# A change to a kernel

A Trainium2 kernel in raw Bass. Each change is traced through the code before it is run; then its result is given, and at the end why.

## The inputs

From the reference program:

~~~python
kernel_name = 'mk_xattn_seq_d4_seqx_r8_82c14f'
~~~

The reference program's inputs, by name, type and shape:

~~~text
x: float32 [32, 64, 128]
ctx_1024: float32 [32, 64, 128]
mask_BxSxS2_ik0: int32 [32, 64, 64]
mask_BxSxS2_if1: int32 [32, 64, 64]
mask_BxSxS_ik0: int32 [32, 64, 64]
mask_BxSxS2_ik1: int32 [32, 64, 64]
L0_xattn_sa_wq: float32 [128, 128]
L0_xattn_sa_bq: float32 [128]
L0_xattn_sa_wk: float32 [128, 128]
L0_xattn_sa_bk: float32 [128]
L0_xattn_sa_wv: float32 [128, 128]
L0_xattn_sa_bv: float32 [128]
L0_xattn_sa_wo: float32 [128, 128]
L0_xattn_sa_bo: float32 [128]
L0_xattn_ca_wq: float32 [128, 128]
L0_xattn_ca_bq: float32 [128]
L0_xattn_ca_wk: float32 [128, 128]
L0_xattn_ca_bk: float32 [128]
L0_xattn_ca_wv: float32 [128, 128]
L0_xattn_ca_bv: float32 [128]
L0_xattn_ca_wo: float32 [128, 128]
L0_xattn_ca_bo: float32 [128]
L0_xattn_ff_w1: float32 [128, 512]
L0_xattn_ff_b1: float32 [512]
L0_xattn_ff_w2: float32 [512, 128]
L0_xattn_ff_b2: float32 [128]
L0_xattn_ln1_g: float32 [128]
L0_xattn_ln1_b: float32 [128]
L0_xattn_ln2_g: float32 [128]
L0_xattn_ln2_b: float32 [128]
L0_xattn_ln3_g: float32 [128]
L0_xattn_ln3_b: float32 [128]
L1_xattn_norm1_w: float32 [128]
L1_xattn_norm2_w: float32 [128]
L1_xattn_norm3_w: float32 [128]
L1_xattn_sa_wq: float32 [128, 128]
L1_xattn_sa_wk: float32 [128, 128]
L1_xattn_sa_wv: float32 [128, 128]
L1_xattn_sa_wo: float32 [128, 128]
L1_xattn_ca_wq: float32 [128, 128]
L1_xattn_ca_wk: float32 [128, 128]
L1_xattn_ca_wv: float32 [128, 128]
L1_xattn_ca_wo: float32 [128, 128]
L1_xattn_gate_w: float32 [8, 128]
L1_xattn_exp_w1: float32 [8, 512, 128]
L1_xattn_exp_w2: float32 [8, 128, 512]
L1_xattn_sh_w1: float32 [512, 128]
L1_xattn_sh_w2: float32 [128, 512]
L2_xattn_Wq: float32 [128, 128]
L2_xattn_bq: float32 [128]
L2_xattn_Wk: float32 [128, 128]
L2_xattn_bk: float32 [128]
L2_xattn_Wv: float32 [128, 128]
L2_xattn_bv: float32 [128]
L2_xattn_Wo: float32 [128, 128]
L2_xattn_bo: float32 [128]
L2_xattn_ln_g: float32 [128]
L2_xattn_ln_b: float32 [128]
L3_xattn_W_q: float32 [128, 128]
L3_xattn_W_k: float32 [128, 128]
L3_xattn_W_v: float32 [128, 128]
L3_xattn_W_o: float32 [128, 128]
L3_xattn_w1: float32 [128, 128]
L3_xattn_b1: float32 [128]
L3_xattn_w2: float32 [128, 128]
L3_xattn_b2: float32 [128]
~~~

## The kernel

This version passes the check below. Parts that the changes do not touch are left out, as marked.

~~~python
from contextlib import ExitStack
import numpy as np
import concourse.bass as bass
from concourse import mybir
F32 = mybir.dt.float32
F32R = mybir.dt.float32r
BF16 = mybir.dt.bfloat16
I32 = mybir.dt.int32
U32 = mybir.dt.uint32
ACT = mybir.ActivationFunctionType
ALU = mybir.AluOpType
AX = mybir.AxisListType
B, S, D = 32, 64, 128
TOK = 2 * S
NP = B // 2
E, HID = 8, 512
HC = HID // 128
TILE = 512
NT = B * S // TILE
SUB = TILE // 128
EPS = 1e-5
NEG = -1e20
HEADS = [16, 16, 16, 16, 16, 8]
SELF = [True, False, True, False, False, False]
MASKED = [True, True, True, True, True, False]
POST = ["ln", "ln", "rms", "rms", "ln", "none"]
LN_BEFORE = [0, NP, 2 * NP, 2 * NP, 2 * NP, 3 * NP]
VECS = ["bq0", "bk0", "bq1", "bk1", "bq4", "bk4", "bv0", "bv1", "bv4",
        "g1", "b1", "g2", "b2", "n1", "n2", "n3", "gL2", "bL2", "ffb2", "l3b1", "l3b2"] + \
       [f"ffb1_{c}" for c in range(HC)]
VCOL = {name: n for n, name in enumerate(VECS)}
ROWS = ["g1", "b1", "g2", "b2", "g3", "b3", "gL2", "bL2", "bo0", "bo1", "bo4"]
ROW = {name: n for n, name in enumerate(ROWS)}
BIASED = {0: 0, 1: 1, 4: 2}
C_ID, C_G, C_J16, C_J8, C_IOTA, C_END = 0, 128, 132, 136, 138, 146
OFF_PROJ, OFF_V, OFF_SCORE, OFF_PV, OFF_OUT, OFF_XT = 0, 1, 2, 3, 4, 5
OFF_F = 6
OFF_FY, OFF_FN, OFF_FB = 7, 8, 9
OFF_R1, OFF_R2, OFF_RT = 6, 7, 9
OFF_L3, OFF_ST = 7, 8
FF, RO, LAST = 1, 3, 5
STEADY = [6, 10, 10, 10, 6, 8]
LAST_OFF = OFF_FB
class Pair:
    def __init__(self, phase, i, half, parity):
        self.phase, self.i, self.p = phase, i, parity
        self.n = i + NP * phase
        self.half = half + NP // 2 * phase
def run_slots(eng, phases, slot, before=(), after=()):
    def fixed(s):
        def at(off):
            m = s - off
            if not 0 <= m < len(phases) * NP:
                return None
            i = m % NP
            return Pair(phases[m // NP], i, i // 2, i % 2)
        return at
    before, after = dict(before), dict(after)
    for part, phase in enumerate(phases):
# ... lines 60 to 67 left out
                def at(off, h=h, u=u):
                    return Pair(phase, 2 * h + (u - off), h + (u - off) // 2, (u - off) % 2)
# ... lines 70 to 72 left out
GROUPS = [[0, 1, 2, 3], [4, 5]]
def build(nc, a, out_t):
    ctx = ExitStack()
    with ctx:
        def sb(name, shape, dt=F32):
            return ctx.enter_context(nc.sbuf_tensor(name, shape, dt))
        def sem(name):
            return ctx.enter_context(nc.semaphore(name))
        cst = sb("cst", [128, C_END])
        sel = sb("sel", [128, E, 128], F32R)
        idb = sb("idb", [128, 128], BF16)
        vec = sb("vec", [128, len(VECS)])
        rows = sb("rows", [128, len(ROWS), D])
        wat = sb("wat", [128, 6, 4, D])
        ffw1, ffw2 = sb("ffw1", [128, 1, HID]), sb("ffw2", [128, 1, HC, D])
        mow1_hi, mow1_lo, mow2_hi, mow2_lo = (sb(k, [128, 1 + E, HID], F32R)
                                              for k in ("mow1_hi", "mow1_lo", "mow2_hi", "mow2_lo"))
        stage_w = sb("stage_w", [128, 2, HID])
        l3w1, l3w2 = sb("l3w1", [128, 1, D]), sb("l3w2", [128, 1, 1, D])
        gatew = sb("gatew", [128, 128])
        ident, maskg = cst[:, C_ID:C_ID + 128], cst[:, C_G:C_G + 4]
        iota = cst[:, C_IOTA:C_IOTA + E]
        x_tok = sb("x_tok", [128, NP, D])
        x_t = sb("x_t", [128, NP * TOK])
        row_bias = sb("row_bias", [128, 3, D])
        half_neg = sb("half_neg", [128, 1])
        ones = sb("ones", [128, E])
        inv_h = sb("inv_h", [128, 2, 16])
        stage_x = sb("stage_x", [128, 2, TOK])
        stage_kv = sb("stage_kv", [128, 2, TOK])
        stage_m = sb("stage_m", [128, 2, S], I32)
        q_t, k_t = sb("q_t", [128, 2, TOK]), sb("k_t", [128, 2, TOK])
        q_by_g = sb("q_by_g", [128, 2, 4, TOK])
        k_by_j = sb("k_by_j", [128, 2, 4, TOK])
        prob = sb("prob", [128, 2, 16 * S])
        sel_raw = prob[0:2 * E, 1, :].rearrange("p (e t) -> p e t", e=E)
        v_16 = sb("v_16", [128, 2, 2, 8, 32])
        v_8 = sb("v_8", [128, 2, 2, 4, 32])
        neg_m = sb("neg_m", [128, 2, S], BF16)
        top = sb("top", [128, 2, 16])
        prob_t = sb("prob_t", [128, 2, 2, 512])
        total = sb("total", [128, 2, 16])
# ... lines 115 to 152 left out
        ps = ctx.enter_context(nc.psum_tensor("ps", [128, 8, 512], F32))
        B_PROJ, B_HEADS, B_OUT, B_F = 4, 5, 6, 7
        XT, FB, OUT, TURN = (slice(128 * n, 128 * n + 128) for n in range(4))
        B_GATE, B_ACC, B_TAIL = (3, 4), (5, 6), 7
        h_banks = 3
        loaded = {k: sem(f"loaded_{k}") for k in ("small", "x_tok", "rows", "wat", "ff", "l3", "sel")}
        set_zero, set_id, set_bv, set_sel, set_mm, set_bias = (
            sem(k) for k in ("set_zero", "set_id", "set_bv", "set_sel", "set_mm", "set_bias"))
        ld_x = [sem(f"ld_x{p}") for p in range(2)]
        ld_kv = [sem(f"ld_kv{p}") for p in range(2)]
        ld_m = [sem(f"ld_m{p}") for p in range(2)]
        proj_d, vproj_d, score_d, pt0_d, pt1_d, rt_d, pv_d, out_d, xt_d = (
            sem(k) for k in ("proj_d", "vproj_d", "score_d", "pt0_d", "pt1_d", "rt_d", "pv_d", "out_d", "xt_d"))
        q_e, k_e, v_e, exp_d, pt0_e, pt1_e, rt_e, xt_e = (
            sem(k) for k in ("q_e", "k_e", "v_e", "exp_d", "pt0_e", "pt1_e", "rt_e", "xt_e"))
        top_d, sub_d, sum_d, rcp_d, inv_d, heads_d, y_d, bns_d, agg_d, spread_d, norm_d = (
            sem(k) for k in ("top_d", "sub_d", "sum_d", "rcp_d", "inv_d", "heads_d", "y_d", "bns_d", "agg_d", "spread_d", "norm_d"))
        neg_d = sem("neg_d")
        qg_d, kj_d, rstd_d, gsc_d, res_d = (sem(k) for k in ("qg_d", "kj_d", "rstd_d", "gsc_d", "res_d"))
        f_h, f_r, f_acc, f_o, f_turn, f_y, f_st, f_ag, f_sp, f_rs, f_nn, f_z, f_w, f_x, f_ms, f_rr, f_xn, f_back, f_xt = (
            sem(f"f_{k}") for k in ("h", "r", "acc", "o", "turn", "y", "st", "ag", "sp", "rs", "nn", "z", "w", "x",
                                    "ms", "rr", "xn", "back", "xt"))
        l_h, l_r, l_acc, l_o, l_y = (sem(f"l_{k}") for k in ("h", "r", "acc", "o", "y"))
        r_x, r_l, r_lc, r_mx, r_ix, r_gap, r_exp, r_fx, r_den, r_g1, r_g2, r_h, r_a, r_gf, r_gh, r_g, r_t, r_te = (
            sem(f"r_{k}") for k in ("x", "l", "lc", "mx", "ix", "gap", "exp", "fx", "den", "g1", "g2", "h", "a", "gf", "gh", "g",
                                    "t", "te"))
        m_xh, m_x, m_h, m_act, m_hi, m_lo, m_lop, m_acc, m_gate, m_gate_e, m_first, m_mul, m_add, m_turn, m_y, m_back, m_xt, m_res = (
            sem(f"m_{k}") for k in ("xh", "x", "h", "act", "hi", "lo", "lop", "acc", "gate", "gate_e", "first", "mul", "add",
                                    "turn", "y", "back", "xt", "res"))
        ld_w = [sem(f"ld_w{p}") for p in range(2)]
        split_hi, split_lo = sem("split_hi"), sem("split_lo")
        stored = sem("stored")
        def v(name):
            return vec[:, VCOL[name]:VCOL[name] + 1]
        def heads(pair):
            return HEADS[pair.phase]
        def tiles(eng, body):
            body(0, True)
            with eng.Fori(1, NT) as t:
                body(t, False)
        def wait_apart(eng, sem_, value):
            eng.wait_ge(loaded["small"], 48)
            eng.wait_ge(sem_, value)
        def wait_pair(eng, sem_, pair, back=0, apart=False):
            if isinstance(pair.n, int) and pair.n - back < 0:
                return
            (wait_apart if apart else lambda e, *x: e.wait_ge(*x))(eng, sem_, pair.n + (1 - back))
        def wait_own(eng, sem_, pr, back=0, apart=False):
            if isinstance(pr.i, int) and pr.i - back < 0:
                return
            (wait_apart if apart else lambda e, *x: e.wait_ge(*x))(eng, sem_, pr.i + (1 - back))
        def piece(n):
            e, which = divmod(n, 2)
            return ((mow1_hi[:, e, :], mow1_lo[:, e, :]), (mow2_hi[:, e, :], mow2_lo[:, e, :]))[which]
# ... lines 207 to 209 left out
        def low_by_pool(k):
            return k % 2 == 1
        def wait_low(eng, k, t):
            made = (1 + E) * HC // 2
            eng.wait_ge(m_lop if low_by_pool(k) else m_lo, made * t + (k // 2 + 1))
        def follows(at, off, phase):
            pr = at(off)
            return pr if pr is not None and pr.phase == phase else None
        block = ctx.enter_context(nc.Block())
        @block.sync
        def _(sp):
            sp.dma_start(wat[:, 0:1, :, :], a["wat"][:, 0:1, :, :]).then_inc(loaded["wat"], 16)
            sp.dma_start(vec[:, :], a["vec"]).then_inc(loaded["small"], 16)
            sp.dma_start(cst[:, :], a["cst"]).then_inc(loaded["small"], 16)
            sp.dma_start(sel_raw, a["sel"]).then_inc(loaded["sel"], 16)
            sp.dma_start(gatew[:, :], a["gatew"]).then_inc(loaded["small"], 16)
            def load_ff():
                sp.dma_start(ffw1[:, :, :], a["ffw1"]).then_inc(loaded["ff"], 16)
                sp.dma_start(ffw2[:, :, :, :], a["ffw2"]).then_inc(loaded["ff"], 16)
            def load_piece(n):
                e, which = divmod(n, 2)
                if n >= 2:
                    sp.wait_ge(split_lo, n - 1)
                sp.dma_start(stage_w[:, n % 2, :], a["mow2" if which else "mow1"][:, e, :]).then_inc(ld_w[n % 2], 16)
            def load_last():
                sp.dma_start(l3w1[:, :, :], a["l3w1"]).then_inc(loaded["l3"], 16)
                sp.dma_start(l3w2[:, :, :, :], a["l3w2"]).then_inc(loaded["l3"], 16)
# ... lines 237 to 256 left out
            def slot(at):
                pr = at(OFF_PROJ)
                if pr is not None:
                    load(pr)
                pr = follows(at, OFF_ST, LAST)
                if pr is not None:
                    wait_own(sp, l_y, pr)
                    cols = bass.ds(pr.i * TOK, TOK)
                    sp.dma_start(out_t[:, cols], x_t[:, cols]).then_inc(stored, 16)
# ... lines 266 to 270 left out
        def _(pool):
# ... lines 272 to 279 left out
            def slot(at):
# ... lines 281 to 293 left out
                if pr is not None:
                    p = pr.p
                    wait_own(pool, f_nn, pr)
                    wait_own(pool, f_x, pr, 2)
                    pool.tensor_tensor(z_f[:, p, :], n_f[:, p, :], rows[:, ROW["g3"], :], ALU.mult).then_inc(f_z, 1)
                    wait_own(pool, f_z, pr)
                    wait_own(pool, f_xn, pr, 2)
# ... lines 301 to 303 left out
                if pr is not None and POST[pr.phase] == "ln":
# ... lines 305 to 311 left out
                    wait_pair(pool, norm_d, pr)
                    if not (isinstance(pr.n, int) and pr.n == 0):
                        pool.wait_ge(res_d, pr.n)
                    pool.tensor_tensor(scaled[:, p, :], normed[:, p, :], g, ALU.mult).then_inc(gsc_d, 1)
                    pool.wait_ge(gsc_d, pr.i + LN_BEFORE[pr.phase] + 1)
                    pool.tensor_tensor(x_tok[:, pr.i, :], scaled[:, p, :], b, ALU.add).then_inc(res_d, 1)
                elif pr is not None and POST[pr.phase] == "rms":
                    wait_pair(pool, y_d, pr, 0, apart=True)
                    pool.tensor_copy(x_tok[:, pr.i, :], y[:, pr.p, :]).then_inc(res_d, 1)
                pr = at(OFF_PROJ)
                if pr is not None:
                    p = pr.p
                    wait_pair(pool, q_e, pr)
                    wait_pair(pool, score_d, pr, 2)
                    pool.tensor_tensor(q_by_g[:, p, :, :], q_t[:, p:p + 1, :].broadcast_to([128, 4, TOK]),
                                       maskg.unsqueeze(2).broadcast_to([128, 4, TOK]), ALU.mult).then_inc(qg_d, 1)
                pr = at(OFF_OUT)
                if pr is not None and POST[pr.phase] != "none":
                    p = pr.p
                    wait_pair(pool, spread_d, pr)
                    wait_pair(pool, norm_d, pr, 2)
                    pool.tensor_tensor(rstd[:, p, :], spread[:, p, :], half_neg[:, :], ALU.pow)\
                        .then_inc(rstd_d, 1)
                pr = at(OFF_PROJ)
                if pr is not None:
                    p, nj = pr.p, heads(pr) // 4
                    cj = C_J16 if nj == 4 else C_J8
                    wait_pair(pool, k_e, pr)
                    pool.tensor_tensor(k_by_j[:, p, 0:nj, :], k_t[:, p:p + 1, :].broadcast_to([128, nj, TOK]),
                                       cst[:, cj:cj + nj].unsqueeze(2).broadcast_to([128, nj, TOK]), ALU.mult)\
                        .then_inc(kj_d, 1)
                pr = follows(at, OFF_R2, RO)
                if pr is not None:
                    p = pr.p
                    wait_own(pool, r_h, pr)
                    wait_own(pool, r_a, pr)
                    pool.tensor_tensor(gate_f[:, p, :], hot1[:, p, :], hot2[:, p, :], ALU.add).then_inc(r_gf, 1)
                    wait_own(pool, r_gf, pr)
                    wait_own(pool, r_t, pr, 2)
                    pool.tensor_tensor(gates[:, p, 0:E].bitcast(F32R), gate_f[:, p, :], ones[:, :], ALU.mult)\
                        .then_inc(r_gh, 1)
                    wait_own(pool, r_gh, pr)
                    pool.tensor_tensor(gates[:, p, E:2 * E], gate_f[:, p, :], gates[:, p, 0:E], ALU.subtract)\
                        .then_inc(r_g, 1)
            def experts_end(t):
                pool.wait_ge(m_y, t + 1)
                pool.tensor_tensor(x_tok[:, bass.ds(t * SUB, SUB), :], y4,
                                   row_bias[:, 2:3, :].broadcast_to([128, SUB, D]), ALU.add).then_inc(m_res, 1)
            def split_low(n):
                pool.wait_ge(split_hi, n + 1)
                high, low = piece(n)
                pool.tensor_tensor(low, stage_w[:, n % 2, :], high.bitcast(F32), ALU.subtract).then_inc(split_lo, 1)
            def experts(t, first):
                chunks = (1 + E) * HC
                for k in range(chunks):
                    if low_by_pool(k):
                        pool.wait_ge(m_hi, chunks * t + (k + 1))
                        if not (first and k < ring):
                            pool.wait_ge(m_acc, chunks * t + (k - ring + 1))
                        pool.tensor_tensor(hid_lo[:, k % ring, :], hid[:, k % ring, :], hid_hi[:, k % ring, :].bitcast(F32),
                                           ALU.subtract).then_inc(m_lop, 1)
                    if not first and k == 20:
                        experts_end(t - 1)
# ... lines 375 to 379 left out
        def _(pe):
            def bias_rows():
                pe.wait_ge(set_bv, 3)
                pe.wait_ge(loaded["wat"], 32)
                for ph, c in BIASED.items():
                    mm = pe.matmul(ps[:, B_OUT, c * D:(c + 1) * D], bv_cols[:, c, :], wat[:, ph, 3, :],
                                   start=True, stop=True)
                mm.then_inc(set_mm, 1)
            def bias_out():
                pe.wait_ge(set_bias, 1)
            pe.wait_ge(loaded["wat"], 16)
            pe.wait_ge(set_id, 1)
            def slot(at):
                pr = at(OFF_SCORE)
                if pr is not None:
                    p, nj = pr.p, heads(pr) // 4
                    masked = MASKED[pr.phase]
                    hb = min(8, heads(pr))
                    if masked:
                        wait_pair(pe, neg_d, pr)
                    wait_pair(pe, pt1_e, pr, 2)
                    wait_pair(pe, qg_d, pr)
                    wait_pair(pe, kj_d, pr)
                    for bank in range(heads(pr) // hb):
                        if masked:
                            pe.matmul(ps[:, 2 * p + bank, :].rearrange("p (h k) -> p h k", k=S), idb[:, :],
                                      neg_m[:, p:p + 1, :].broadcast_to([128, hb, S]), start=True, stop=False,
                                      skip_group_check=True)
                        per = hb // nj
                        for k in range(per):
                            g = bank * per + k
                            for b in range(2):
                                mm = pe.matmul(
                                    ps[S * b:S * b + S, 2 * p + bank, k * nj * S:(k + 1) * nj * S]
                                    .rearrange("p (h k) -> p h k", k=S),
                                    q_by_g[:, p, g, S * b:S * b + S], k_by_j[:, p, 0:nj, S * b:S * b + S],
                                    start=not masked and k == 0, stop=True, skip_group_check=True)
                    mm.then_inc(score_d, 1)
                pr = follows(at, OFF_FY, FF)
                if pr is not None:
                    wait_own(pe, f_r, pr)
                    for c in range(HC):
                        mm = pe.matmul(ps[:, B_F, 0:TOK], ffw2[:, 0, c, :], hid_f[:, pr.p, c, :], start=c == 0, stop=c == HC - 1)
                    mm.then_inc(f_acc, 1)
                pr = follows(at, OFF_L3, LAST)
                if pr is not None:
                    wait_own(pe, l_r, pr)
                    pe.matmul(ps[:, B_F, 128:128 + TOK], l3w2[:, 0, 0, :], hid_f[:, pr.p, 0, :], start=True, stop=True)\
                        .then_inc(l_acc, 1)
                pr = at(OFF_PV)
                if pr is not None:
                    p, npr = pr.p, heads(pr) // 2
                    wait_pair(pe, exp_d, pr)
                    for half, done in enumerate((pt0_d, pt1_d)):
                        for k in range(npr // 2):
                            q = half * (npr // 2) + k
                            mm = pe.transpose(ps[:, 2 * p + half, k * 128:(k + 1) * 128],
                                              prob[:, p, q * 128:(q + 1) * 128], ident)
                        mm.then_inc(done, 1)
                pr = at(OFF_XT)
                if pr is not None:
                    wait_pair(pe, norm_d, pr)
                    if pr.phase == FF or pr.phase == FF + 1:
                        done = follows(at, OFF_FN, FF)
                        if done is not None:
                            wait_own(pe, f_y, done)
                    done = follows(at, OFF_FB, FF)
                    if done is not None:
                        wait_own(pe, f_xn, done)
                        pe.transpose(ps[:, B_OUT, FB], xn_f[:, done.p, :], ident).then_inc(f_back, 1)
                    pe.transpose(ps[:, B_OUT, XT], normed[:, pr.p, :], ident).then_inc(xt_d, 1)
                pr = follows(at, OFF_RT, RO)
                if pr is not None:
                    wait_own(pe, r_te, pr, 1)
                    wait_own(pe, r_g, pr)
                    pe.wait_ge(r_lc, min(pr.i + 3, NP) if isinstance(pr.i, int) else pr.i + 3)
                    pe.transpose(ps[0:2 * E, B_F, 0:TOK], gates[:, pr.p, :], ident).then_inc(r_t, 1)
                pr = at(OFF_V)
                if pr is not None:
# ... lines 459 to 465 left out
                    for b in range(2):
                        for par in range(2):
                            mm = pe.matmul(ps[S * par:S * par + S, B_PROJ, 256 + 64 * b:320 + 64 * b]
                                           .rearrange("p (h d) -> p h d", d=dk),
                                           stage_kv[:, p, S * b:S * b + S], wv[:, par], start=True, stop=True,
                                           skip_group_check=True)
                    mm.then_inc(vproj_d, 1)
                pr = at(OFF_PROJ)
                if pr is not None:
                    ph, p = pr.phase, pr.p
                    pe.wait_ge(ld_x[p], 16 * (pr.half + 1))
                    pe.wait_ge(ld_kv[p], 16 * (pr.half + 1))
                    pe.matmul(ps[:, B_PROJ, 0:128], wat[:, ph, 0, :], stage_x[:, p, :], start=True, stop=True)
                    pe.matmul(ps[:, B_PROJ, 128:256], wat[:, ph, 1, :], stage_kv[:, p, :], start=True, stop=True)\
                        .then_inc(proj_d, 1)
                pr = at(OFF_PV)
                if pr is not None:
                    wait_pair(pe, inv_d, pr)
                    wait_pair(pe, rt_e, pr, 1)
                    if at(OFF_V) is None:
                        pe.wait_ge(v_e, NP * (pr.phase + 1))
                    pe.transpose(ps[:, B_PROJ, 384:512], inv[:, pr.p, :], ident).then_inc(rt_d, 1)
                pr = at(OFF_OUT)
                if pr is not None:
                    wait_pair(pe, heads_d, pr)
# ... lines 491 to 497 left out
                    if done is not None:
                        wait_own(pe, f_o, done)
                        pe.transpose(ps[:, B_OUT, TURN], sum_f[:, done.p, :], ident).then_inc(f_turn, 1)
                    pe.matmul(ps[:, B_OUT, OUT], heads_t[:, pr.p, :], wat[:, pr.phase, 3, :], start=True, stop=True)\
                        .then_inc(out_d, 1)
                pr = follows(at, OFF_F, FF)
                if pr is not None:
# ... lines 505 to 509 left out
                    for c in range(HC):
                        mm = pe.matmul(ps[:, B_F, c * 128:(c + 1) * 128], ffw1[:, 0, c * 128:(c + 1) * 128], x,
                                       start=True, stop=True)
                    mm.then_inc(f_h, 1)
                pr = follows(at, OFF_F, LAST)
                if pr is not None:
# ... lines 516 to 529 left out
                if pr is not None:
# ... lines 531 to 537 left out
                    for b in range(2):
                        for k in range(step):
                            for g in range(4):
                                q = g * step + k
                                half, c = divmod(q, npr // 2)
                                mm = pe.matmul(ps[32 * g:32 * g + 32, B_HEADS, S * b:S * b + S],
                                               vb[:, p, b, q, :],
                                               prob_t[:, p, half, c * 128 + S * b:c * 128 + S * b + S],
                                               start=k == 0, stop=k == step - 1, skip_group_check=True)
                    mm.then_inc(pv_d, 1)
            chunks = (1 + E) * HC
            def product(out, w_hi, w_lo, m_hi_, m_lo_, start, stop):
                pe.matmul(out, w_hi, m_hi_, start=start, stop=False)
                pe.matmul(out, w_hi, m_lo_, start=False, stop=False)
                return pe.matmul(out, w_lo, m_hi_, start=False, stop=stop)
            def turn(t):
                pe.wait_ge(m_add, E * t + E)
                if not (isinstance(t, int) and t == 0):
                    pe.wait_ge(m_xt, t)
                for s in range(SUB):
                    mm = pe.transpose(ps[:, B_TAIL, s * 128:(s + 1) * 128], mlp_o[:, s * 128:(s + 1) * 128], ident)
                mm.then_inc(m_turn, 1)
            def back(t):
                pe.wait_ge(m_y, t + 1)
                for s in range(SUB):
                    mm = pe.transpose(ps[:, B_TAIL, s * 128:(s + 1) * 128], y4[:, s, :], ident)
                mm.then_inc(m_back, 1)
            def experts(t, first):
                if first:
# ... lines 567 to 570 left out
                for k in range(chunks + lag):
                    if k < chunks:
# ... lines 573 to 576 left out
                        product(ps[:, k % h_banks, :], mow1_hi[:, e, cols], mow1_lo[:, e, cols], x_hi[:, :], x_lo[:, :],
                                True, True).then_inc(m_h, 1)
                        if e >= 1 and c == 0:
                            if not (first and e <= 2):
                                pe.wait_ge(m_gate_e, E * t + (e - 2))
                            pe.matmul(ps[:, B_GATE[e % 2], :], sel[:, e - 1, :], gates_t[:, bass.ds(t * TILE, TILE)], start=True, stop=True).then_inc(m_gate, 1)
                    if k >= lag:
                        q = k - lag
# ... lines 585 to 606 left out
        def _(act):
# ... lines 608 to 613 left out
            def slot(at):
# ... lines 615 to 655 left out
                if pr is not None:
                    wait_own(act, r_t, pr)
                    act.activation(gates_t[0:2 * E, bass.ds(pr.i * TOK, TOK)], ps[0:2 * E, B_F, 0:TOK], ACT.Copy).then_inc(r_te, 1)
                pr = at(OFF_PROJ)
                if pr is not None:
                    p = pr.p
                    wait_pair(act, proj_d, pr)
                    turned = at(OFF_PV)
                    if turned is not None:
                        wait_pair(act, rt_d, turned)
                    wait_pair(act, qg_d, pr, 2)
                    wait_pair(act, kj_d, pr, 2)
                    for n, (dst, done) in enumerate(((q_t, q_e), (k_t, k_e))):
                        src = ps[:, B_PROJ, 128 * n:128 * n + 128]
                        if pr.phase in biases:
                            act.activation(dst[:, p, :], src, ACT.Identity, bias=v(biases[pr.phase][n])).then_inc(done, 1)
                        else:
                            act.activation(dst[:, p, :], src, ACT.Copy).then_inc(done, 1)
                pr = at(OFF_PV)
                if pr is not None:
                    p = pr.p
# ... lines 677 to 693 left out
                if pr is not None:
                    p, w = pr.p, heads(pr) * S
                    wait_pair(act, sub_d, pr)
                    act.activation(prob[:, p, 0:w], prob[:, p, 0:w], ACT.Exp,
                                   scale=float(D // heads(pr)) ** -0.5).then_inc(exp_d, 1)
                pr = at(OFF_V)
                if pr is not None:
# ... lines 701 to 724 left out
                if pr is not None and POST[pr.phase] != "ln":
                    p = pr.p
                    wait_pair(act, xt_d, pr, 2)
                    if POST[pr.phase] == "rms":
                        wait_pair(act, res_d, pr, 2)
                        wait_pair(act, rstd_d, pr)
                        act.activation(normed[:, p, :], y[:, p, :], ACT.Copy, scale=rstd[:, p, :]).then_inc(norm_d, 1)
                    else:
                        act.wait_ge(res_d, LAST * NP - 1 if isinstance(pr.i, int) and pr.i == 0 else LAST * NP)
                        wait_pair(act, y_d, pr)
                        act.activation(normed[:, p, :], y[:, p, :], ACT.Copy).then_inc(norm_d, 1)
            chunks = (1 + E) * HC
            def back(t):
                act.wait_ge(m_back, t + 1)
                act.activation(x_t[:, bass.ds(t * TILE, TILE)], ps[:, B_TAIL, :], ACT.Copy).then_inc(m_xt, 1)
# ... lines 740 to 763 left out
        def _(dve):
            dve.wait_ge(loaded["small"], 48)
            dve.tensor_scalar(idb[:, :], ident, NEG, None, ALU.mult).then_inc(set_id, 1)
            for ph, c in BIASED.items():
                dve.tensor_copy(bv_cols[:, c, :], v(f"bv{ph}").broadcast_to([128, TOK])).then_inc(set_bv, 1)
            dve.wait_ge(loaded["sel"], 16)
            dve.wait_ge(set_zero, 6)
            dve.tensor_copy(sel[0:2 * E, :, :], sel_raw).then_inc(set_sel, 1)
            dve.wait_ge(set_sel, 1)
            def residuals():
                dve.wait_ge(set_mm, 1)
                dve.wait_ge(loaded["rows"], 16)
                bo = rows[:, ROW["bo0"]:ROW["bo0"] + 3, :]
                dve.tensor_tensor(row_bias[:, :, :], ps[:, B_OUT, 0:3 * D].rearrange("p (c d) -> p c d", c=3), bo, ALU.add)\
                    .then_inc(set_bias, 1)
                dve.wait_ge(set_bias, 1)
                dve.tensor_tensor(row_bias[:, 1, :], row_bias[:, 1, :], rows[:, ROW["b1"], :], ALU.add).then_inc(set_bias, 1)
                dve.wait_ge(loaded["x_tok"], 16)
                dve.tensor_tensor(x_tok[:, :, :], x_tok[:, :, :], row_bias[:, 0:1, :].broadcast_to([128, NP, D]), ALU.add)\
                    .then_inc(set_bias, 1)
                dve.wait_ge(set_bias, 3)
            def slot(at):
# ... lines 786 to 794 left out
                if pr is not None:
# ... lines 796 to 798 left out
                    dve.tensor_reduce(total[:, p, 0:nh], prob[:, p, 0:nh * S].rearrange("p (h k) -> p h k", k=S),
                                      AX.X, ALU.add).then_inc(sum_d, 1)
                pr = at(OFF_XT)
                if pr is not None and POST[pr.phase] == "ln":
                    p = pr.p
                    wait_pair(dve, xt_d, pr, 2)
                    wait_pair(dve, rstd_d, pr)
                    wait_pair(dve, res_d, pr, 2)
                    dve.tensor_scalar(normed[:, p, :], y[:, p, :], moments[:, p, 0:1], rstd[:, p, :],
                                      ALU.subtract, ALU.mult).then_inc(norm_d, 1)
                pr = at(OFF_PV)
                if pr is not None:
                    p, nh = pr.p, heads(pr)
                    wait_pair(dve, sum_d, pr)
                    wait_pair(dve, inv_d, pr, 2)
                    dve.reciprocal(inv_h[:, p, 0:nh], total[:, p, 0:nh]).then_inc(rcp_d, 1)
                pr = follows(at, OFF_FN, FF)
                if pr is not None:
# ... lines 817 to 819 left out
                    dve.tensor_scalar(n_f[:, p, :], y_f[:, p, :], mom_f[:, p, 0:1], rstd_f[:, p, :],
                                      ALU.subtract, ALU.mult).then_inc(f_nn, 1)
                pr = follows(at, OFF_FB, FF)
                if pr is not None:
                    p = pr.p
                    wait_own(dve, f_rr, pr)
                    wait_own(dve, f_back, pr, 2)
                    dve.tensor_scalar(xn_f[:, p, :], w_f[:, p, :], rrms_f[:, p, :], None, ALU.mult).then_inc(f_xn, 1)
                pr = at(OFF_SCORE)
                if pr is not None:
                    p, nh = pr.p, heads(pr)
                    sc = ps[:, 2 * p:2 * p + nh // 8, :].rearrange("p b (h k) -> p (b h) k", k=S)
                    wait_pair(dve, score_d, pr)
                    wait_pair(dve, sub_d, pr, 2)
                    dve.tensor_reduce(top[:, p, 0:nh], sc, AX.X, ALU.max).then_inc(top_d, 1)
                pr = at(OFF_PV)
                if pr is not None:
                    p, nh = pr.p, heads(pr)
                    wait_pair(dve, rcp_d, pr)
                    wait_pair(dve, rt_d, pr, 2)
                    dve.tensor_copy(inv[:, p, :].rearrange("p (h d) -> p h d", h=nh),
                                    inv_h[:, p, 0:nh].unsqueeze(2).broadcast_to([128, nh, D // nh])).then_inc(inv_d, 1)
                pr = at(OFF_PROJ)
                if pr is not None and MASKED[pr.phase]:
                    p = pr.p
                    dve.wait_ge(ld_m[p], 16 * (pr.half + 1))
                    wait_pair(dve, score_d, pr, 2)
                    dve.tensor_scalar(neg_m[:, p, :], stage_m[:, p, :], 0, None, ALU.is_equal).then_inc(neg_d, 1)
                pr = at(OFF_SCORE)
                if pr is not None:
                    p, nh = pr.p, heads(pr)
                    sc = ps[:, 2 * p:2 * p + nh // 8, :].rearrange("p b (h k) -> p (b h) k", k=S)
                    wait_pair(dve, top_d, pr)
                    wait_pair(dve, pt1_d, pr, 2)
                    wait_pair(dve, sum_d, pr, 2)
                    dve.tensor_tensor(prob[:, p, 0:nh * S].rearrange("p (h k) -> p h k", k=S), sc,
                                      top[:, p, 0:nh].unsqueeze(2).broadcast_to([128, nh, S]), ALU.subtract)\
                        .then_inc(sub_d, 1)
                one, two = follows(at, OFF_R1, RO), follows(at, OFF_R2, RO)
                if two is not None:
                    q = two.p
                    wait_own(dve, r_ix, two)
                    dve.tensor_copy(best_f[:, q, :], best_at[:, q, :]).then_inc(r_fx, 1)
                    wait_own(dve, r_exp, two)
                    dve.tensor_scalar(den[:, q, :], e_gap[:, q, :], 1.0, None, ALU.add).then_inc(r_den, 1)
                if one is not None:
# ... lines 866 to 871 left out
                if one is not None:
                    wait_own(dve, r_lc, one, apart=True)
                    dve.max(best[:, p, :], logit[:, p, :]).then_inc(r_mx, 1)
                if two is not None:
                    wait_own(dve, r_g1, two)
                    dve.tensor_tensor(gate2[:, q, :], e_gap[:, q, :], gate1[:, q, :], ALU.mult).then_inc(r_g2, 1)
                    wait_own(dve, r_fx, two)
                    wait_own(dve, r_gf, two, 2)
                    dve.tensor_scalar(hot1[:, q, :], iota, best_f[:, q, 0:1], gate1[:, q, :],
                                      ALU.is_equal, ALU.mult).then_inc(r_h, 1)
                if one is not None:
                    wait_own(dve, r_mx, one, apart=True)
                    dve.max_index(best_at[:, p, :], best[:, p, :], logit[:, p, :]).then_inc(r_ix, 1)
                    dve.tensor_tensor(gap[:, p, :], best[:, p, 1:2], best[:, p, 0:1], ALU.subtract).then_inc(r_gap, 1)
                if two is not None:
                    wait_own(dve, r_g2, two)
                    dve.tensor_scalar(hot2[:, q, :], iota, best_f[:, q, 1:2], gate2[:, q, :],
                                      ALU.is_equal, ALU.mult).then_inc(r_a, 1)
                pr = at(OFF_OUT)
                if pr is not None:
# ... lines 892 to 894 left out
                    if ph > 0:
# ... lines 896 to 899 left out
                        else:
                            dve.wait_ge(res_d, RES_BEFORE[ph - 1] + 1 + pr.i)
                    if not (isinstance(pr.n, int) and pr.n < 2) and POST[ph] != "none":
                        wait_pair(dve, res_d, pr, 2)
                    dve.tensor_tensor(y[:, p, :], ps[:, B_OUT, OUT], x_tok[:, pr.i, :], ALU.add).then_inc(y_d, 1)
                pr = at(OFF_OUT)
                if pr is not None:
                    p, ph = pr.p, pr.phase
                    if POST[ph] == "ln":
                        wait_pair(dve, y_d, pr)
                        dve.bn_stats(stats[:, p, :], y[:, p, :]).then_inc(bns_d, 1)
                        wait_pair(dve, bns_d, pr, apart=True)
                        dve.bn_aggr(moments[:, p, :], stats[:, p, :]).then_inc(agg_d, 1)
                        wait_pair(dve, agg_d, pr)
                        dve.tensor_scalar(spread[:, p, :], moments[:, p, 1:2], EPS, None, ALU.add).then_inc(spread_d, 1)
                    elif POST[ph] == "rms":
                        wait_pair(dve, y_d, pr)
                        dve.tensor_tensor_reduce(squares[:, p, :], y[:, p, :], y[:, p, :], 1.0 / D, EPS,
                                                 ALU.mult, ALU.add, spread[:, p, :]).then_inc(spread_d, 1)
                pr = follows(at, OFF_FY, FF)
                if pr is not None:
                    p = pr.p
                    wait_own(dve, f_turn, pr)
                    wait_own(dve, f_nn, pr, 2)
                    wait_pair(dve, res_d, pr)
                    dve.tensor_tensor(y_f[:, p, :], ps[:, B_OUT, TURN], x_tok[:, pr.i, :], ALU.add).then_inc(f_y, 1)
                    wait_own(dve, f_y, pr)
                    dve.bn_stats(stats_f[:, p, :], y_f[:, p, :]).then_inc(f_st, 1)
                    wait_own(dve, f_st, pr, apart=True)
                    dve.bn_aggr(mom_f[:, p, :], stats_f[:, p, :]).then_inc(f_ag, 1)
                    wait_own(dve, f_ag, pr)
                    dve.tensor_scalar(spread_f[:, p, :], mom_f[:, p, 1:2], EPS, None, ALU.add).then_inc(f_sp, 1)
                pr = follows(at, OFF_FN, FF)
                if pr is not None:
                    p = pr.p
                    wait_own(dve, f_x, pr)
                    dve.tensor_tensor_reduce(z_f[:, p, :], w_f[:, p, :], w_f[:, p, :], 1.0 / D, EPS,
                                             ALU.mult, ALU.add, meansq_f[:, p, :]).then_inc(f_ms, 1)
                pr = follows(at, OFF_L3, LAST)
                if pr is not None:
# ... lines 940 to 942 left out
            def experts_end(t):
                dve.wait_ge(m_turn, t + 1)
                if not (isinstance(t, int) and t == 0):
                    dve.wait_ge(m_res, t)
                dve.tensor_tensor(y4, ps[:, B_TAIL, :].rearrange("p (s d) -> p s d", s=SUB),
                                  x_tok[:, bass.ds(t * SUB, SUB), :], ALU.add).then_inc(m_y, 1)
            def split_high(n):
                dve.wait_ge(ld_w[n % 2], 16 * (n // 2 + 1))
                dve.tensor_copy(piece(n)[0], stage_w[:, n % 2, :]).then_inc(split_hi, 1)
            def weigh(e, t):
                if not (isinstance(t, int) and t == 0 and e == 1):
                    dve.wait_ge(m_add, E * t + (e - 1))
                dve.wait_ge(m_gate_e, E * t + e)
                dve.wait_ge(m_acc, (1 + E) * HC * t + HC * (e + 1))
                dve.tensor_tensor(weighted, ps[:, B_ACC[e % 2], :], gate_b[:, e % 2, :], ALU.mult)\
                    .then_inc(m_mul, 1)
                dve.wait_ge(m_first, t + 1)
                dve.wait_ge(m_mul, E * t + e)
                dve.tensor_tensor(mlp_o, mlp_o, weighted, ALU.add).then_inc(m_add, 1)
            def experts(t, first):
# ... lines 963 to 969 left out
                dve.wait_ge(m_xh, t + 1)
                dve.tensor_tensor(x_lo[:, :], x, x_hi[:, :].bitcast(F32), ALU.subtract).then_inc(m_x, 1)
                if not first:
                    weigh(E, t - 1)
                for k in range(chunks):
# ... lines 975 to 978 left out
                    if not low_by_pool(k):
                        dve.wait_ge(m_hi, chunks * t + (k + 1))
                        dve.tensor_tensor(hid_lo[:, k % ring, :], hid[:, k % ring, :], hid_hi[:, k % ring, :].bitcast(F32),
                                          ALU.subtract).then_inc(m_lo, 1)
                    if k % HC == HC - 1 and k >= 3 * HC - 1:
                        weigh(k // HC - 1, t)
# ... lines 985 to 989 left out
            experts_end(NT - 1)
            dve.sem_inc(bns_d, 2 * NP)
            dve.sem_inc(agg_d, 2 * NP)
            run_slots(dve, GROUPS[1], slot)
RES_BEFORE = [NP * sum(k != "none" for k in POST[:n]) for n in range(len(POST))]
def constants():
    r = np.arange(128)
    cst = np.zeros((128, C_END), np.float32)
    cst[:, C_ID:C_ID + 128] = np.eye(128)
    cst[:, C_G:C_G + 4] = r[:, None] // 32 == np.arange(4)
    cst[:, C_J16:C_J16 + 4] = r[:, None] % 32 // 8 == np.arange(4)
    cst[:, C_J8:C_J8 + 2] = r[:, None] % 32 // 16 == np.arange(2)
    cst[:, C_IOTA:C_IOTA + E] = np.arange(E)
    sel = np.zeros((2, E, E, 128), np.float32)
    sel[:, np.arange(E), np.arange(E)] = 1.0
    sel = sel.reshape(2 * E, E, 128)
    return cst, sel
def kernel(**inputs):
    import concourse.bacc as _bacc
# ... lines 1009 to 1011 left out
    cst, sel = constants()
# ... lines 1013 to 1055 left out
    for name, arr in arrays.items():
        arr = np.ascontiguousarray(arr)
        feed[f"in_{name}"] = arr
        aps[name] = nc.dram_tensor(f"in_{name}", arr.shape, mybir.dt.from_np(arr.dtype), kind="ExternalInput").ap()
    out_t = nc.dram_tensor("out_t", [D, NP * TOK], F32, kind="ExternalOutput").ap()
# ... lines 1061 to 1064 left out
~~~

## The check

Each version is built for the chip and then run in the instruction-level simulator with its race detector on. The run must end, and the outputs must be finite and agree with the reference within bounds. A version can fail by a data race, a semaphore race, a deadlock, NaN or inf, wrong values, a read of memory that it has not written, or a refusal by the build. The simulator fills memory that was never written with NaN and refuses most reads of bytes that still belong to an earlier tile.

## Change 1, to the kernel above

~~~diff
--- before.py
+++ after.py
@@ -32,7 +32,7 @@
 ROWS = ["g1", "b1", "g2", "b2", "g3", "b3", "gL2", "bL2", "bo0", "bo1", "bo4"]
 ROW = {name: n for n, name in enumerate(ROWS)}
 BIASED = {0: 0, 1: 1, 4: 2}
-C_ID, C_G, C_J16, C_J8, C_IOTA, C_END = 0, 128, 132, 136, 138, 146
+C_ID, C_J16, C_J8, C_IOTA, C_END = 0, 128, 132, 134, 142
 OFF_PROJ, OFF_V, OFF_SCORE, OFF_PV, OFF_OUT, OFF_XT = 0, 1, 2, 3, 4, 5
 OFF_F = 6
 OFF_FY, OFF_FN, OFF_FB = 7, 8, 9
@@ -90,7 +90,7 @@
         stage_w = sb("stage_w", [128, 2, HID])
         l3w1, l3w2 = sb("l3w1", [128, 1, D]), sb("l3w2", [128, 1, 1, D])
         gatew = sb("gatew", [128, 128])
-        ident, maskg = cst[:, C_ID:C_ID + 128], cst[:, C_G:C_G + 4]
+        ident = cst[:, C_ID:C_ID + 128]
         iota = cst[:, C_IOTA:C_IOTA + E]
         x_tok = sb("x_tok", [128, NP, D])
         x_t = sb("x_t", [128, NP * TOK])
@@ -102,7 +102,6 @@
         stage_kv = sb("stage_kv", [128, 2, TOK])
         stage_m = sb("stage_m", [128, 2, S], I32)
         q_t, k_t = sb("q_t", [128, 2, TOK]), sb("k_t", [128, 2, TOK])
-        q_by_g = sb("q_by_g", [128, 2, 4, TOK])
         k_by_j = sb("k_by_j", [128, 2, 4, TOK])
         prob = sb("prob", [128, 2, 16 * S])
         sel_raw = prob[0:2 * E, 1, :].rearrange("p (e t) -> p e t", e=E)
@@ -168,7 +167,7 @@
         top_d, sub_d, sum_d, rcp_d, inv_d, heads_d, y_d, bns_d, agg_d, spread_d, norm_d = (
             sem(k) for k in ("top_d", "sub_d", "sum_d", "rcp_d", "inv_d", "heads_d", "y_d", "bns_d", "agg_d", "spread_d", "norm_d"))
         neg_d = sem("neg_d")
-        qg_d, kj_d, rstd_d, gsc_d, res_d = (sem(k) for k in ("qg_d", "kj_d", "rstd_d", "gsc_d", "res_d"))
+        kj_d, rstd_d, gsc_d, res_d = (sem(k) for k in ("kj_d", "rstd_d", "gsc_d", "res_d"))
         f_h, f_r, f_acc, f_o, f_turn, f_y, f_st, f_ag, f_sp, f_rs, f_nn, f_z, f_w, f_x, f_ms, f_rr, f_xn, f_back, f_xt = (
             sem(f"f_{k}") for k in ("h", "r", "acc", "o", "turn", "y", "st", "ag", "sp", "rs", "nn", "z", "w", "x",
                                     "ms", "rr", "xn", "back", "xt"))
@@ -318,13 +317,6 @@
                 elif pr is not None and POST[pr.phase] == "rms":
                     wait_pair(pool, y_d, pr, 0, apart=True)
                     pool.tensor_copy(x_tok[:, pr.i, :], y[:, pr.p, :]).then_inc(res_d, 1)
-                pr = at(OFF_PROJ)
-                if pr is not None:
-                    p = pr.p
-                    wait_pair(pool, q_e, pr)
-                    wait_pair(pool, score_d, pr, 2)
-                    pool.tensor_tensor(q_by_g[:, p, :, :], q_t[:, p:p + 1, :].broadcast_to([128, 4, TOK]),
-                                       maskg.unsqueeze(2).broadcast_to([128, 4, TOK]), ALU.mult).then_inc(qg_d, 1)
                 pr = at(OFF_OUT)
                 if pr is not None and POST[pr.phase] != "none":
                     p = pr.p
@@ -337,6 +329,7 @@
                     p, nj = pr.p, heads(pr) // 4
                     cj = C_J16 if nj == 4 else C_J8
                     wait_pair(pool, k_e, pr)
+                    wait_pair(pool, score_d, pr, 2)
                     pool.tensor_tensor(k_by_j[:, p, 0:nj, :], k_t[:, p:p + 1, :].broadcast_to([128, nj, TOK]),
                                        cst[:, cj:cj + nj].unsqueeze(2).broadcast_to([128, nj, TOK]), ALU.mult)\
                         .then_inc(kj_d, 1)
@@ -389,32 +382,32 @@
                 pe.wait_ge(set_bias, 1)
             pe.wait_ge(loaded["wat"], 16)
             pe.wait_ge(set_id, 1)
+            def score_round(pr, r):
+                p, nj = pr.p, heads(pr) // 4
+                masked = MASKED[pr.phase]
+                for bank in range(2):
+                    rows_g = slice(32 * (2 * bank + r), 32 * (2 * bank + r) + 32)
+                    for b in range(2):
+                        mm = pe.matmul(
+                            ps[S * b:S * b + S, 2 * p + bank, r * nj * S:(r + 1) * nj * S].rearrange("p (h k) -> p h k", k=S),
+                            q_t[rows_g, p, S * b:S * b + S], k_by_j[rows_g, p, 0:nj, S * b:S * b + S],
+                            start=not masked and r == 0, stop=True, skip_group_check=True)
+                return mm
             def slot(at):
                 pr = at(OFF_SCORE)
                 if pr is not None:
-                    p, nj = pr.p, heads(pr) // 4
-                    masked = MASKED[pr.phase]
-                    hb = min(8, heads(pr))
-                    if masked:
+                    p = pr.p
+                    if MASKED[pr.phase]:
                         wait_pair(pe, neg_d, pr)
                     wait_pair(pe, pt1_e, pr, 2)
-                    wait_pair(pe, qg_d, pr)
+                    wait_pair(pe, q_e, pr)
                     wait_pair(pe, kj_d, pr)
-                    for bank in range(heads(pr) // hb):
-                        if masked:
+                    if MASKED[pr.phase]:
+                        for bank in range(2):
                             pe.matmul(ps[:, 2 * p + bank, :].rearrange("p (h k) -> p h k", k=S), idb[:, :],
-                                      neg_m[:, p:p + 1, :].broadcast_to([128, hb, S]), start=True, stop=False,
+                                      neg_m[:, p:p + 1, :].broadcast_to([128, 8, S]), start=True, stop=False,
                                       skip_group_check=True)
-                        per = hb // nj
-                        for k in range(per):
-                            g = bank * per + k
-                            for b in range(2):
-                                mm = pe.matmul(
-                                    ps[S * b:S * b + S, 2 * p + bank, k * nj * S:(k + 1) * nj * S]
-                                    .rearrange("p (h k) -> p h k", k=S),
-                                    q_by_g[:, p, g, S * b:S * b + S], k_by_j[:, p, 0:nj, S * b:S * b + S],
-                                    start=not masked and k == 0, stop=True, skip_group_check=True)
-                    mm.then_inc(score_d, 1)
+                    score_round(pr, 0)
                 pr = follows(at, OFF_FY, FF)
                 if pr is not None:
                     wait_own(pe, f_r, pr)
@@ -436,6 +429,9 @@
                             mm = pe.transpose(ps[:, 2 * p + half, k * 128:(k + 1) * 128],
                                               prob[:, p, q * 128:(q + 1) * 128], ident)
                         mm.then_inc(done, 1)
+                        scored = at(OFF_SCORE)
+                        if half == 0 and scored is not None:
+                            score_round(scored, 1).then_inc(score_d, 1)
                 pr = at(OFF_XT)
                 if pr is not None:
                     wait_pair(pe, norm_d, pr)
@@ -478,6 +474,9 @@
                     pe.matmul(ps[:, B_PROJ, 0:128], wat[:, ph, 0, :], stage_x[:, p, :], start=True, stop=True)
                     pe.matmul(ps[:, B_PROJ, 128:256], wat[:, ph, 1, :], stage_kv[:, p, :], start=True, stop=True)\
                         .then_inc(proj_d, 1)
+                pr = at(OFF_SCORE)
+                if pr is not None and at(OFF_PV) is None:
+                    score_round(pr, 1).then_inc(score_d, 1)
                 pr = at(OFF_PV)
                 if pr is not None:
                     wait_pair(pe, inv_d, pr)
@@ -663,8 +662,7 @@
                     turned = at(OFF_PV)
                     if turned is not None:
                         wait_pair(act, rt_d, turned)
-                    wait_pair(act, qg_d, pr, 2)
-                    wait_pair(act, kj_d, pr, 2)
+                    wait_pair(act, score_d, pr, 2)
                     for n, (dst, done) in enumerate(((q_t, q_e), (k_t, k_e))):
                         src = ps[:, B_PROJ, 128 * n:128 * n + 128]
                         if pr.phase in biases:
@@ -828,10 +826,10 @@
                 pr = at(OFF_SCORE)
                 if pr is not None:
                     p, nh = pr.p, heads(pr)
-                    sc = ps[:, 2 * p:2 * p + nh // 8, :].rearrange("p b (h k) -> p (b h) k", k=S)
+                    sc = ps[:, 2 * p:2 * p + 2, 0:nh * S // 2].rearrange("p b (h k) -> p b h k", k=S)
                     wait_pair(dve, score_d, pr)
                     wait_pair(dve, sub_d, pr, 2)
-                    dve.tensor_reduce(top[:, p, 0:nh], sc, AX.X, ALU.max).then_inc(top_d, 1)
+                    dve.tensor_reduce(top[:, p, 0:nh].rearrange("p (b h) -> p b h", b=2), sc, AX.X, ALU.max).then_inc(top_d, 1)
                 pr = at(OFF_PV)
                 if pr is not None:
                     p, nh = pr.p, heads(pr)
@@ -848,12 +846,13 @@
                 pr = at(OFF_SCORE)
                 if pr is not None:
                     p, nh = pr.p, heads(pr)
-                    sc = ps[:, 2 * p:2 * p + nh // 8, :].rearrange("p b (h k) -> p (b h) k", k=S)
+                    sc = ps[:, 2 * p:2 * p + 2, 0:nh * S // 2].rearrange("p b (h k) -> p b h k", k=S)
                     wait_pair(dve, top_d, pr)
                     wait_pair(dve, pt1_d, pr, 2)
                     wait_pair(dve, sum_d, pr, 2)
-                    dve.tensor_tensor(prob[:, p, 0:nh * S].rearrange("p (h k) -> p h k", k=S), sc,
-                                      top[:, p, 0:nh].unsqueeze(2).broadcast_to([128, nh, S]), ALU.subtract)\
+                    dve.tensor_tensor(prob[:, p, 0:nh * S].rearrange("p (b h k) -> p b h k", b=2, k=S), sc,
+                                      top[:, p, 0:nh].rearrange("p (b h) -> p b h", b=2).unsqueeze(3)
+                                      .broadcast_to([128, 2, nh // 2, S]), ALU.subtract)\
                         .then_inc(sub_d, 1)
                 one, two = follows(at, OFF_R1, RO), follows(at, OFF_R2, RO)
                 if two is not None:
@@ -996,7 +995,6 @@
     r = np.arange(128)
     cst = np.zeros((128, C_END), np.float32)
     cst[:, C_ID:C_ID + 128] = np.eye(128)
-    cst[:, C_G:C_G + 4] = r[:, None] // 32 == np.arange(4)
     cst[:, C_J16:C_J16 + 4] = r[:, None] % 32 // 8 == np.arange(4)
     cst[:, C_J8:C_J8 + 2] = r[:, None] % 32 // 16 == np.arange(2)
     cst[:, C_IOTA:C_IOTA + E] = np.arange(E)
~~~

### Trace

1. Hunks in order.
   - Constants: `C_G` is dropped, so the columns become J16 128, J8 132, IOTA 134, END 142.
   - `maskg`, the `q_by_g` buffer and the semaphore `qg_d` are removed.
   - Pool: the `q_by_g` product goes, with its waits on `q_e` and `score_d` back 2. The `k_by_j` product gains `wait_pair(pool, score_d, pr, 2)`.
   - PE: `score_round(pr, r)` issues 32-row matmuls from `q_t` and `k_by_j` into banks 2p and 2p+1. Round 0 stands at the score place. Round 1 stands after the first half of the PV transposes, or after PROJ when no PV pair exists, and carries `score_d`.
   - ACT: the waits on `qg_d` and `kj_d` back 2 become `score_d` back 2.
   - DVE: the max and the subtract view scores as [128, 2, nh/2, 64] over two banks.
   - `constants()`: the group mask line goes.

2. Constants. J16 fills 128..131, J8 fills 132..133 (two columns, `np.arange(2)`), and IOTA fills 134..141, ending at `C_END` = 142. The DRAM tensor takes `arr.shape`, and `sp.dma_start(cst[:, :], a["cst"])` moves the full width. The reads are `cst[:, cj:cj + nj]`, four columns at 128 or two at 132. These agree.

3. Head arithmetic. Are the sums the same without the q mask? Before, rows outside 32g..32g+31 were multiplied by zero; now only those rows are contracted, with g = 2*bank + r.
   - 16 heads: nj = 4, round r writes columns r*256..r*256+255, and head = 8*bank + 4r + j = 4g + j. The j mask is `r % 32 // 8`, so head h owns rows 8h..8h+7.
   - 8 heads: nj = 2, columns r*128..r*128+127, head = 4*bank + 2r + j = 2g + j, rows 16h onward.

   The DVE view takes `0:nh * S // 2`: 512 or 256 columns in each bank, exactly those written. `prob` is flattened (b h k), which gives head order b*(nh/2)+h. The order is kept.

4. Accumulation bits.
   - Masked phases 0 to 4 have 16 heads. The mask matmul has N = 8*64 = 512, `start=True`, over 128 partitions of each bank; both rounds have `start=False` and add.
   - Phase 5 is unmasked. Round 0 has `start=True` for b = 0 (partitions 0-63) and b = 1 (64-127), each clearing its own quadrants. Round 1 has `start=False` into columns 128..255, whose bits are clear, so it overwrites; the Trainium skill's PSUM page states this per quadrant and column.

   Does something between the rounds clear or set those bits? The PV transposes go to `2 * p + half` of pair i-1, of the other parity, hence the other two banks. V and PROJ write bank 4, FY and L3 write bank 7. Nothing touches the open banks.

5. Row tiles on one bank. The skill forbids two row tiles writing one bank at once. Round 0 sends rows 0-31 to bank 2p and rows 64-95 to bank 2p+1. Round 1 sends rows 32-63 to 2p and 96-127 to 2p+1. Within a round no bank sees two row tiles; the two b's share a row tile and differ in partitions.

   Between the rounds of one pair stand transposes with a 128-row operand, or the 128-row PROJ matmuls when PV is absent. Those use every row group. Before round 0, the mask matmuls do too; in phase 5 the preceding slot ends in full-row PV work. So no small tile of round 0 can still be running beside round 1: MATMULs start and complete in program order, and a full-array one separates them.

6. Operand legality. `lhsT` is [32, 64] and `rhs` is [32, nj, 64], both starting at the same partition among 0, 32, 64, 96. Output starts are 0 or 64. The tensor engine page lists 0/32/64/96 as tile positions for both. N is 256 or 128, within one bank. The output partition pattern of 64 at 64b is unchanged. The row start is wholly new; nothing printed opposes it.

   DVE: the subtract has one PSUM input (`sc`) and one SBUF input (`top`). Each pattern has three free dims [2, nh/2, 64], which fits the three 3-D patterns that the skill gives for this instruction layout. `unsqueeze(3)` on [128, 2, nh/2] gives the last dim to broadcast. The reduce output is [128, 2, nh/2]. Shapes match.

7. One `score_d` per pair? The first slot with a score in a group has score i = 0, PROJ i = 2 and no PV: the late branch increments. The next slot has score 1 and PV 0: the increment follows half 0. A middle trip always has both. Last: score 15 of the last phase with PV 14 increments; then PV 15 has `scored` None and skips. The branches exclude each other, so the counts stay n+1. The left-out lines of `run_slots` are not needed for this, beyond `at` as printed.

8. Buffers after the removed waits.
   - `q_t` is now read by PE directly. PE waits `q_e` for the pair. ACT rewrites the parity for pair n after `score_d` >= n-1, meaning pair n-2's round 1 has completed, and earlier matmuls complete before it.
   - `k_t`: ACT overwrites it two pairs later. Pool's read of pair n-2 finished before `kj_d`, which PE awaited before producing that `score_d`. The order is transitive.
   - `k_by_j`: Pool lost the wait that `q_by_g` carried; the added `score_d` back 2 stands directly before the write.
   - Score banks: `pt1_e` back 2 stands before the mask and round 0. Phase 5 now also uses bank 2p+1, but its PV transposes already used that bank and the same wait covers it. DVE reads only after `score_d`, and PE refills with transposes only after `exp_d`.

9. Deadlock. `score_d` for pair i now comes after the FY wait `f_r`, the L3 wait `l_r` and `exp_d` of pair i-1. `exp_d`(i-1) needs `sub_d`(i-1), which needs `score_d`(i-1): an earlier slot, no loop.

   Does ACT's new wait in PROJ close a loop? ACT in slot s waits `score_d` for pair s-2, which PE emits in the same slot. Slot 2: PE issues PROJ then round 1, neither needing slot 2's ACT PROJ; ACT then goes on. Steady slot: PE needs `f_r`/`l_r` first. If ACT made those after its PROJ part of the same slot, it would already be stuck, because ACT there waits `proj_d` of that slot, which PE emits after the same `f_r`/`l_r` waits. So the counts that PE waits for in this slot are not made after ACT's PROJ part of this slot. The exact lines of ACT's `slot` are left out.

10. DVE and Pool side. DVE reaches the score max after `sum_d`, `norm_d` and `rcp_d` work on earlier pairs, and waits `score_d`; PE's later `inv_d` wait comes after round 1, so DVE is free to proceed to `inv`. Pool's `rstd` stands before `k_by_j` and needs `spread_d` from DVE's end of slot; DVE gets there once `score_d` of this slot exists, and PE's round 1 needs only older `kj_d`. In the late branch the added predecessors include the V and PROJ inputs; the `neg_d` side of the loads needs older scores only. Slot 2's `neg_d` for pair 2 waits `score_d` of pair 0, which PE produces without it. No cycle appears.

11. Weighing. No fault is met in the printed lines. The riskiest new access is PE reading `q_t` directly over two separated rounds, closed by `wait_pair(act, score_d, pr, 2)`; next is two row tiles on one bank, closed by the bank split inside `score_round` and the full-row transposes between rounds. Residual doubt lies with the builder's treatment of the row start 96 and with left-out lines. The forecast is a pass.

Verdict before the run: it passes the check (chance of passing: 82 in 100).

### Result

The version failed with a data race.

~~~text
PsumBankConflict: PSUM bank conflict (core 0): PE WRITE(ps) and the earlier PE WRITE(ps) both use PSUM bank 0, partitions 0-31, and nothing orders them: the earlier instruction is PE instruction #11 and engine PE is only synchronized with PE instructions through #8. PSUM collision: two Tensor Engine matmuls from different row tiles (stationary operands at SBUF partitions 0 and 32, tiling mode 32x64) write the same PSUM bank quadrant (partitions 0-63 and 0-63) without ordering. The PE array runs different row tiles of one tiling mode concurrently; on trn2 this is NRT error 1004 (PSUM_COLLISION) at 4 or more fp32 columns per matmul and silently wrong sums at 1-2 columns.
Prior Instruction I-2005 :  PE Matmult out=[dt.float32@ps_set:[[4096, 64], [1, 256]]] in=[dt.float32@k_by_j_set:[[1024, 32], [128, 4], [1, 64]], dt.float32@q_t_set:[[256, 32], [1, 64]]] start_tensor_calc=False stop_tensor_calc=True tile_size=(32, 64) tile_position=(0, 0) 
Current Instruction I-2019 :  PE Matmult out=[dt.float32@ps_set+256:[[4096, 64], [1, 256]]] in=[dt.float32@k_by_j_set+32768:[[1024, 32], [128, 4], [1, 64]], dt.float32@q_t_set+8192:[[256, 32], [1, 64]]] start_tensor_calc=False stop_tensor_calc=True tile_size=(32, 64) tile_position=(32, 0) 
~~~

## Trying a fix

The message sets PE Matmult I-2019 (stationary `q_t` from partition 32, columns from 256) against I-2005 (partition 0, columns 0..255), both 32x64 tiles writing bank 0, partitions 0-63. These are rounds 1 and 0 of pair 0, b = 0, bank 2p. The change splits one pair over row tiles, and `score_round(pr, 1)` follows `score_round(pr, 0)` with no wait that covers it: I-2005 is PE instruction #11, while PE is synchronized through #8 only. Step 5 took the full-row matmuls between the rounds as ordering; they supply none that this check credits, and different columns do not separate a bank. The repair needs a completion count of round 0, awaited by PE before round 1. Inside `score_round` one wait covers both call places, early and late, and both banks.

~~~diff
--- before.py
+++ after.py
@@ -167,5 +167,5 @@
         top_d, sub_d, sum_d, rcp_d, inv_d, heads_d, y_d, bns_d, agg_d, spread_d, norm_d = (
             sem(k) for k in ("top_d", "sub_d", "sum_d", "rcp_d", "inv_d", "heads_d", "y_d", "bns_d", "agg_d", "spread_d", "norm_d"))
-        neg_d = sem("neg_d")
+        neg_d, round_d = sem("neg_d"), sem("round_d")
         kj_d, rstd_d, gsc_d, res_d = (sem(k) for k in ("kj_d", "rstd_d", "gsc_d", "res_d"))
         f_h, f_r, f_acc, f_o, f_turn, f_y, f_st, f_ag, f_sp, f_rs, f_nn, f_z, f_w, f_x, f_ms, f_rr, f_xn, f_back, f_xt = (
@@ -384,4 +384,6 @@
             pe.wait_ge(set_id, 1)
             def score_round(pr, r):
+                if r == 1:
+                    wait_pair(pe, round_d, pr)
                 p, nj = pr.p, heads(pr) // 4
                 masked = MASKED[pr.phase]
@@ -408,5 +410,5 @@
                                       neg_m[:, p:p + 1, :].broadcast_to([128, 8, S]), start=True, stop=False,
                                       skip_group_check=True)
-                    score_round(pr, 0)
+                    score_round(pr, 0).then_inc(round_d, 1)
                 pr = follows(at, OFF_FY, FF)
                 if pr is not None:
~~~

The last matmul of round 0 raises `round_d` to n + 1, and matmuls complete in order, so the wait covers all four before round 1 writes. PE issued them earlier in the same slot, so no deadlock arises; the next increment follows the wait in PE's order. The semaphore takes the place of the removed `qg_d`. Across pairs `pt1_e` orders a bank's reuse. The doubt left is a second fault in the four-dimensional DVE views or in phase 5's unmasked start; a pass is likely. Chance of passing: 86 in 100.

The patched version passed the check.

The run confirms that completion of round 0, counted by `round_d`, is the order that the check wanted; the patched version was not run on a chip. The patch cures the fault that the check reports and keeps the 32-row tiles. PE now waits for round 0 to complete before it issues round 1. The increments of `pt1_e` stand in left-out lines, so the try's sentence on the reuse of a bank across pairs rests on lines that are not shown. The wait serves both call places, and no other printed matmul is split into row tiles.

## Why change 1 failed

The deciding rule is on the Trainium skill's PSUM page: different row tiles may not access one bank at the same time, and software has to order them. The message applies it per tiling mode. Before the change `q_by_g[:, p, g, ...]` and `k_by_j[:, p, 0:nj, ...]` contracted all 128 rows, so one score bank never saw two row tiles.

On a chip the skill page measures error 1004 for such a collision. Whether this pair would overlap is not run: full-row matmuls stand between the rounds, and the message speaks of row tiles of one tiling mode. The harm is unclear.

The trace in hindsight. Step 5 went wrong. It named the right pair and rule, then closed on "a full-array one separates them". It assumed that in-order start and completion of matmuls, with a 128-row instruction between, counts as the ordering that the check asks for. The tensor engine page reports row-tile matmuls starting about 4 ns apart, in order yet concurrent. The printed code shows that `score_round(pr, 0)` carries no `then_inc`, and that the waits before round 1 name older pairs (`exp_d` of the preceding pair) or other data. Looking for a semaphore from round 0 to round 1 would have found none; the patched version has one.

Step 11 repeated the error by naming "the full-row transposes between rounds" as the closing line. Step 5's finding that no bank sees two row tiles within one round holds.

To carry over. When a full-row matmul is split into smaller row tiles, pair every two different row tiles of one tiling mode that write one PSUM bank and quadrant. For example, give them different banks, or put between them an explicit drain or a PE wait for a semaphore whose count implies the earlier one's completion. Issue order and intervening full-row matmuls did not satisfy this check.
